# A change to a kernel

A Trainium2 kernel in raw Bass. Each change is traced through the code before it is run; then its result is given, and at the end why.

## The inputs

From the reference program:

~~~python
kernel_name = 'mk_cond_seq_d2_seqx_r4_4ecc62'
~~~

The reference program's inputs, by name, type and shape:

~~~text
x: float32 [16, 256, 256]
cond_1024: float32 [16, 256]
mask_BxS_bf1: bool [16, 256]
L0_cond_w_proj: float32 [512, 256]
L0_cond_b_proj: float32 [512]
L0_cond_rms_weight: float32 [256]
L1_cond_wq: float32 [256, 256]
L1_cond_bq: float32 [256]
L1_cond_wk: float32 [256, 256]
L1_cond_bk: float32 [256]
L1_cond_wv: float32 [256, 256]
L1_cond_bv: float32 [256]
L1_cond_wo: float32 [256, 256]
L1_cond_bo: float32 [256]
L1_cond_ln1_g: float32 [256]
L1_cond_ln1_b: float32 [256]
L1_cond_ada1_w: float32 [256, 512]
L1_cond_ada1_b: float32 [512]
L1_cond_ln2_g: float32 [256]
L1_cond_ln2_b: float32 [256]
L1_cond_ada2_w: float32 [256, 512]
L1_cond_ada2_b: float32 [512]
L1_cond_ff_w1: float32 [256, 1024]
L1_cond_ff_b1: float32 [1024]
L1_cond_ff_w2: float32 [1024, 256]
L1_cond_ff_b2: float32 [256]
~~~

## The kernel

This version passes the check below. Parts that the changes do not touch are left out, as marked.

~~~python
from contextlib import ExitStack
import numpy as np
import concourse.bass as bass
from concourse import mybir
F32 = mybir.dt.float32
F32R = mybir.dt.float32r
U8 = mybir.dt.uint8
ACT = mybir.ActivationFunctionType
ALU = mybir.AluOpType
AX = mybir.AxisListType
P = 128
NB, SEQ, D = 16, 256, 256
NH, HD = 16, 16
FF = 1024
NT = SEQ // P
KD = D // P
MF = FF // P
PAIRS = NH // 2
QUADS = NH // 4
STK = 64
VW = 32
EPS_RMS, EPS_LN, EPS_Q = 1e-6, 1e-5, 1e-5
ROUND = 1.5 * 2.0 ** 23
MASKED = 1e30
V_G, V_B, V_ADA, V_BV, V_F1, V_SPLIT, V_SEL = 0, 4, 8, 16, 18, 26, 27
V_ONE = V_SEL + NB
V_N = V_ONE + 1
R_QK, R_O, R_F, R_N = 0, 2 * D, 3 * D, 4 * D
SETUP_COND = 10
SETUP_WSUM = SETUP_COND + 1
SETUP_WQ = SETUP_WSUM + 2 * KD + 7
SETUP_EMB = SETUP_WQ + 4
SETUP_AFF = SETUP_EMB + 4
SETUP_ALL = SETUP_AFF + 6
PE_CT, PE_SUM, PE_EMB, PE_ADA, PE_BIAS = 1, 2, 3, 4, 5
def build(nc, x_in, cond, cond_t, mask, wproj_t, rows48, vecs, bias_row, rope, ident_in,
          wqkv_in, wo_in, ada1_in, ada2_in, w1_in, w2_in, out):
    with ExitStack() as ctx:
        def sb(name, shape, dt=F32):
            return ctx.enter_context(nc.sbuf_tensor(name, shape, dt))
        def pb(name, shape):
            return ctx.enter_context(nc.psum_tensor(name, shape, F32))
        def sem(name):
            return ctx.enter_context(nc.semaphore(name))
        X = sb("X", [P, NB * NT, D])
# ... lines 46 to 95 left out
        on = sb("on", [P, KD, SEQ])
        rbc = sb("rbc", [P, KD, SEQ])
        onf = sb("onf", [P, KD, SEQ])
        onT = sb("onT", [P, 2, KD, SEQ], F32R)
        mixed = nc.dram_tensor("mixed", (2, QUADS, P, SEQ), F32, kind="Internal").ap()
        rsums = nc.dram_tensor("rsums", (2, NH, SEQ), F32, kind="Internal").ap()
# ... lines 102 to 121 left out
        mb = [pb(f"mb{i}", [P, 512]) for i in range(3)]
# ... lines 123 to 132 left out
        sel_ready, ab_done = sem("sel_ready"), sem("ab_done")
        xt_done, h_f, h_hi, hT_ready = (sem(n) for n in ("xt_done", "h_f", "h_hi", "hT_ready"))
        qk_done, rotated, summed, hi_ready, tok_ready = (sem(n) for n in ("qk_done", "rotated", "summed", "hi_ready", "tok_ready"))
        tq_done = [sem("tq_done0"), sem("tq_done1")]
# ... lines 137 to 141 left out
        mix_put = [sem("mix_put0"), sem("mix_put1")]
        mix_in = [sem("mix_in0"), sem("mix_in1")]
        sums_in, rsum_ready, rsum_put, rsum_in = (sem(n) for n in ("sums_in", "rsum_ready", "rsum_put", "rsum_in"))
        on_f, on_hi, ont_ready = (sem(n) for n in ("on_f", "on_hi", "ont_ready"))
        wo_done, x2_ready = sem("wo_done"), sem("x2_ready")
        bn2_s, mv2_ready, rstd2_s, rstd2_ready, xh2_ready = (sem(n) for n in ("bn2_s", "mv2_ready", "rstd2_s", "rstd2_ready", "xh2_ready"))
        xt2_done, h2_f, h2_hi, h2T_ready, f1_done = (sem(n) for n in ("xt2_done", "h2_f", "h2_hi", "h2T_ready", "f1_done"))
        gelued, g_hi, g_ready, f2_done, y_ready = (sem(n) for n in ("gelued", "g_hi", "g_ready", "f2_done", "y_ready"))
        stored = [sem("stored0"), sem("stored1")]
        def ff_bank(m):
            return (s1, s2)[m // 4][:, m // 2 % 2, m % 2, :]
        def wait(eng, s, value):
            if not isinstance(value, int) or value > 0:
                eng.wait_ge(s, value)
        def pipeline(eng, iteration):
            for b in range(-3, 2):
                iteration(b, b % 2, b // 2)
            with eng.Fori(0, (NB - 5) // 2) as i:
                for u in range(2):
                    iteration(i * 2 + (2 + u), u, i + 1)
            for b in range(2 + (NB - 5) // 2 * 2, NB):
                iteration(b, b % 2, b // 2)
        def live(b):
            return not isinstance(b, int) or 0 <= b < NB
        def first(b):
            return isinstance(b, int) and b == -3
        def last(b):
            return isinstance(b, int) and b == NB - 1
        def feed_forward(eng, iteration):
            for n in range(1, 4):
                iteration(n, n % 2, n // 2)
            with eng.Fori(0, (NB - 5) // 2) as i:
                for u in range(2):
                    iteration(i * 2 + (4 + u), u, i + 2)
            for n in range(4 + (NB - 5) // 2 * 2, NB + 1):
                iteration(n, n % 2, n // 2)
        block = ctx.enter_context(nc.Block())
        def by(s, per, n):
            return lambda batch: (s, batch * per + n)
        USES = [(0, 1, by(stk_ready[1], 4, 1)), (1, 1, by(stk_ready[1], 4, 2)),
                (2, 1, by(stk_ready[1], 4, 3)), (0, 1, by(stk_ready[1], 4, 4)),
                (1, 0, by(mrow_ready, 2, 2)), (2, 3, by(x1_ready, 1, 1)),
                (0, 2, by(rotated, 2, 1)), (1, 2, by(rotated, 2, 2)),
                (2, 1, by(mrow_ready, 2, 1)),
                (0, 1, by(v_ready, 1, 1)),
                (1, 2, by(stk_ready[0], 4, 1)), (2, 2, by(stk_ready[0], 4, 2)),
                (0, 2, by(stk_ready[0], 4, 3)), (1, 2, by(stk_ready[0], 4, 4)),
                (2, -1, by(x2_ready, 1, 1)), (1, 3, by(h_f, 1, 1))]
        (U_STK1, U_MT1, U_AB, U_QK, U_MT0, U_V, U_STK0, U_WO, U_XT) = (
            (0, 1, 2, 3), 4, 5, (6, 7), 8, 9, (10, 11, 12, 13), 14, 15)
        x2_bank0 = s1[:, 0].rearrange("p t n -> p (t n)")
        def bank(k):
            return mb[USES[k][0]]
        def bank_free(eng, b, k):
            m = USES[k][0]
            while True:
                b, k = (b, k - 1) if k else (b - 1, len(USES) - 1)
                if isinstance(b, int) and b < -3:
                    return
                if USES[k][0] == m and live(b + USES[k][1]):
                    break
            s, value = USES[k][2](b + USES[k][1])
            wait(eng, s, value)
        @block.sync
        def _(sp):
# ... lines 207 to 219 left out
            def load_x(b, par):
                sp.dma_start(X[:, bass.ds(b * NT, NT), :],
                             x_in[bass.ds(b * SEQ, SEQ), :].rearrange("(t p) n -> p t n", p=P)).then_inc(x_loaded[par], 16)
# ... lines 223 to 231 left out
            def maxima_to_stacks(par, u):
                for j in range(2):
                    sp.dma_start(qst[STK * j:STK * j + 1, par, 4 * u:4 * u + 4, :].bitcast(F32),
                                 mrow[32 * u + 4 * j:32 * u + 4 * j + 4, :].bitcast(F32)).then_inc(max_in[u], 16)
            def put_mixed(n, par, c):
                if live(n):
                    wait(sp, ot_ready, 4 * n + 2 * c + 2)
                    sp.dma_start(mixed[par, 2 * c:2 * c + 2].rearrange("g p n -> p g n"),
                                 oT[:, par, 2 * c:2 * c + 2, :]).then_inc(mix_put[c], 16)
                    for g in (2 * c, 2 * c + 1):
                        sp.dma_start(sums[32 * g:32 * g + 32, :], oT[HD:P:VW, par, g, :]).then_inc(sums_in, 16)
            def get_mixed(n, par, c):
                if live(n):
                    wait(sp, mix_put[c], 16 * (n + 1))
                    wait(sp, on_f, n)
                    rows = mixed[par, 2 * c:2 * c + 2].rearrange("g (j r) n -> (g j) r n", r=VW)
                    sp.dma_start(on[:, c, :], rows[:, 0:HD, :]).then_inc(mix_in[c], 16)
            def put_rsum(n, par):
                if live(n):
                    wait(sp, rsum_ready, n + 1)
                    sp.dma_start(rsums[par].rearrange("h (k n) -> (h k) n", k=8), rsum[:]).then_inc(rsum_put, 16)
            def get_rsum(n, par):
                if live(n):
                    wait(sp, rsum_put, 16 * (n + 1))
                    for c in range(KD):
                        rows = rsums[par, 8 * c:8 * c + 8].rearrange("h (o n) -> h o n", o=1)
                        sp.dma_start(rbc[:, c, :], rows.to_broadcast([8, HD, SEQ])).then_inc(rsum_in, 16)
            def iteration(b, par, hb):
                put_mixed(b - 1, 1 - par, 1)
                if live(b):
                    wait(sp, mrow_ready, 2 * b + 2)
                    maxima_to_stacks(par, 1)
                get_mixed(b - 1, 1 - par, 1)
                if live(b) and live(b + 4):
                    wait(sp, x_loaded[par], (hb + 2) * 16)
                    load_x(b + 4, par)
                put_rsum(b - 1, 1 - par)
                get_rsum(b - 1, 1 - par)
                if live(b + 1):
                    wait(sp, mrow_ready, 2 * b + 3)
                    maxima_to_stacks(1 - par, 0)
                put_mixed(b, par, 0)
                get_mixed(b, par, 0)
            pipeline(sp, iteration)
            put_mixed(NB - 1, 1, 1)
            get_mixed(NB - 1, 1, 1)
            put_rsum(NB - 1, 1)
            get_rsum(NB - 1, 1)
            def store(n, par, hn):
                if live(n - 1):
                    wait(sp, y_ready, n)
                    sp.dma_start(out[bass.ds((n - 1) * SEQ, SEQ), :].rearrange("(t p) n -> p t n", p=P),
                                 yout[:, 1 - par]).then_inc(stored[1 - par], 16)
            feed_forward(sp, store)
            for s in stored:
                sp.wait_ge(s, 16 * NB // 2)
        @block.gpsimd
        def _(pool):
# ... lines 290 to 294 left out
            g.memset(eps_rms[:], EPS_RMS).then_inc(zeroed, 1)
            g.memset(eps_ln[:], EPS_LN).then_inc(zeroed, 1)
            g.memset(nmax[:], 0.0).then_inc(zeroed, 1)
            g.memset(tok[:].bitcast(F32), 0.0).then_inc(zeroed, 1)
            g.memset(val[:], 0.0).then_inc(zeroed, 1)
            pool.wait_ge(zeroed, 9)
            g.memset(tok[:, :, 0, :, 1:2].bitcast(F32), 1.0).then_inc(zeroed, 1)
            g.memset(tok[:, :, 1, :, 0:1].bitcast(F32), 1.0).then_inc(zeroed, 1)
            pool.wait_ge(zeroed, 11)
            def on_lower(n):
                if live(n):
                    wait(pool, on_hi, n + 1)
                    g.tensor_tensor(onT[:, 1], onf[:], onT[:, 0].bitcast(F32), ALU.subtract).then_inc(ont_ready, 1)
            def iteration(b, par, hb):
                f, s, l = b + 2, b + 1, b + 3
                def inverse_rms():
                    if live(l):
                        wait(pool, squared, l + 1)
                        g.tensor_tensor(ss2[:], ss[:], eps_rms[:], ALU.add).then_inc(rin_s, 1)
                        wait(pool, rin_s, l + 1)
                        wait(pool, scaled, l)
                        g.tensor_tensor(rin[:], ss2[:], neg_half[:, 0:NT], ALU.pow).then_inc(rin_ready, 1)
                if live(l):
                    wait(pool, ab_done, l)
                    g.tensor_copy(sel_b[:], vec[0:48, bass.ds(l + V_SEL, 1)].to_broadcast([48, P])).then_inc(sel_ready, 1)
                if first(b):
                    inverse_rms()
                if live(f):
                    wait(pool, h_hi, f + 1)
                    g.tensor_tensor(hT[:, par, 1], hf[:], hT[:, par, 0].bitcast(F32), ALU.subtract).then_inc(hT_ready, 1)
                def add_bo():
                    if live(f):
                        if isinstance(f, int) and f == 0:
                            pool.wait_ge(bias_ready, 1)
                        wait(pool, xh_ready, f + 1)
                        x1 = X[:, bass.ds(f * NT, NT), :]
                        g.tensor_tensor(x1, x1, bias_sb[:, 0:1, :].to_broadcast([P, NT, D]), ALU.add).then_inc(bo_added, 1)
                early = isinstance(b, int) and b < 0
                if not early:
                    add_bo()
                if not first(b):
                    inverse_rms()
                def add(t):
                    if live(f):
                        wait(pool, rotated, 2 * f + t + 1)
                        wait(pool, hi_ready, 2 * (f - 1) + t + 1)
                        g.tensor_tensor(qk[:, t, :], rot[:, t, 0, :], rot[:, t, 1, :], ALU.add).then_inc(summed, 1)
                if live(s):
                    wait(pool, pv_done, 4 * b)
                    for t in range(NT):
                        m = g.tensor_copy(val[:, 1 - par, t, :, HD:HD + 1],
                                          mask_f[:, bass.ds(s, 1), t:t + 1].to_broadcast([P, NH, 1]))
                    m.then_inc(vmask_ready, 1)
                add(0)
                add(1)
                if first(b):
                    for n, (w, raw) in enumerate(((wqkv[:], wqkv_raw), (wo[:], wo_raw), (w2[:], w2_raw))):
                        pool.wait_ge(act_setup, n + 1)
                        g.tensor_tensor(w[:, 1], raw, w[:, 0].bitcast(F32), ALU.subtract).then_inc(pool_setup, 1)
                def lower(t):
                    if live(f):
                        wait(pool, hi_ready, 2 * f + t + 1)
                        slots = tok[:, t].rearrange("p a h (s e) -> p a h s e", e=HD)
                        src = qk[:, t, :].rearrange("p (a h e) -> p a h e", a=2, e=HD)
                        g.tensor_tensor(slots[:, 0, :, 3, :], src[:, 0], slots[:, 0, :, 1, :].bitcast(F32), ALU.subtract)
                        g.tensor_tensor(slots[:, 1, :, 2, :], src[:, 1], slots[:, 1, :, 1, :].bitcast(F32), ALU.subtract)
                        g.tensor_copy(slots[:, 1, :, 0, 1:2],
                                      mask_b[:, bass.ds(f, 1), t:t + 1].to_broadcast([P, NH, 1])).then_inc(tok_ready, 1)
                lower(0)
                lower(1)
                if live(l):
                    wait(pool, mv_ready, l + 1)
                    g.tensor_tensor(var2[:], mv[:, :, 1], eps_ln[:], ALU.add).then_inc(rstd_s, 1)
                    wait(pool, rstd_s, l + 1)
                    wait(pool, xh_ready, l)
                    g.tensor_tensor(rstd[:], var2[:], neg_half[:], ALU.pow).then_inc(rstd_ready, 1)
                if early:
                    add_bo()
                if last(b):
                    rstd2(0)
                    pool.wait_ge(act_setup, 4)
                    g.tensor_tensor(w1[:, 1], w1_raw[:], w1[:, 0].bitcast(F32), ALU.subtract).then_inc(pool_setup, 1)
                    h2_lower(0, 0)
                on_lower(b - 1)
                if last(b):
                    rstd2(1)
            pool.wait_ge(ld["small"], 16 * 6)
            def rstd2(n):
                if live(n):
                    wait(pool, mv2_ready, n + 1)
                    g.tensor_tensor(var2[:], mv[:, :, 1], eps_ln[:], ALU.add).then_inc(rstd2_s, 1)
                    wait(pool, rstd2_s, n + 1)
                    wait(pool, xh2_ready, n)
                    g.tensor_tensor(rstd[:], var2[:], neg_half[:], ALU.pow).then_inc(rstd2_ready, 1)
            def h2_lower(n, par):
                if live(n):
                    wait(pool, h2_hi, n + 1)
                    g.tensor_tensor(hT[:, par, 1], hf[:], hT[:, par, 0].bitcast(F32), ALU.subtract).then_inc(h2T_ready, 1)
            def g_lower(n, par, i):
                if live(n):
                    wait(pool, g_hi, 4 * n + i + 1)
                    m = slice(2 * i, 2 * i + 2)
                    g.tensor_tensor(g_l[:, par, m, :], g_f[i], g_h[:, par, m, :].bitcast(F32), ALU.subtract).then_inc(g_ready, 1)
            def add_b2(n):
                if live(n):
                    wait(pool, xh2_ready, n + 1)
                    x2 = X[:, bass.ds(n * NT, NT), :]
                    g.tensor_tensor(x2, x2, bias_sb[:, 1:2, :].to_broadcast([P, NT, D]), ALU.add).then_inc(b2_added, 1)
            def ff_iteration(n, par, hn):
                rstd2(n + 1)
                g_lower(n, par, 0)
                g_lower(n, par, 1)
                h2_lower(n + 1, 1 - par)
                g_lower(n, par, 2)
                add_b2(n - 1)
                g_lower(n, par, 3)
            pipeline(pool, iteration)
            h2_lower(1, 1)
            g_lower(0, 0, 0)
            g_lower(0, 0, 1)
            on_lower(NB - 1)
            g_lower(0, 0, 2)
            g_lower(0, 0, 3)
            feed_forward(pool, ff_iteration)
        @block.scalar
        def _(act):
            def exp(b, p):
                if live(b):
                    wait(act, s2_done, 8 * b + p + 1)
                    if p % 2 == 0:
                        wait(act, pv_done, 4 * b + p // 2 - 1)
                    nc.scalar.activation(prob[:, (p // 2) % 2, 2 * (p % 2):2 * (p % 2) + 2].rearrange("p j t n -> p (j t n)"),
                                         s2[:].rearrange("p j t n -> p (j t n)"), ACT.Exp,
                                         scale=1.0 / float(np.sqrt(HD))).then_inc(exped, 1)
            def mix_out(b, par, g):
                if live(b):
                    wait(act, pv_done, 4 * b + g + 1)
                    if g == 0:
                        for put in mix_put:
                            wait(act, put, 16 * (b - 1))
                        wait(act, sums_in, 16 * QUADS * (b - 1))
                    nc.scalar.copy(oT[:, par, g, :], po[:, 0:SEQ]).then_inc(ot_ready, 1)
            def stack(n, par, u, w):
                if live(n):
                    t, keys = w // 2, w % 2
                    src = bank((U_STK0, U_STK1)[u][w])[:].rearrange("p (i n) -> p i n", i=4)
                    wait(act, tq_done[u], 4 * n + w + 1)
                    wait(act, s2_done, 8 * (n - 2) + 4 * (u + 1))
                    nc.scalar.copy((qst, kst)[keys][:, par, 4 * u:4 * u + 4, t * P:(t + 1) * P], src).then_inc(stk_ready[u], 1)
            def hi(f, t):
                if live(f):
                    wait(act, summed, 2 * f + t + 1)
                    wait(act, tq_done[1], 4 * (f - 1) + 2 * t + 2)
                    slots = tok[:, t].rearrange("p a h (s e) -> p a h s e", e=HD)
                    src = qk[:, t, :].rearrange("p (a h o e) -> p a h o e", a=2, o=1, e=HD)
                    nc.scalar.copy(slots[:, 0, :, 1:3, :], src[:, 0].to_broadcast([P, NH, 2, HD]))
                    nc.scalar.copy(slots[:, 1, :, 1:4:2, :],
                                   src[:, 1].to_broadcast([P, NH, 2, HD])).then_inc(hi_ready, 1)
            def affine2(n, src):
                if live(n):
                    wait(act, xt2_done, n + 1)
                    wait(act, h2T_ready, n)
                    for k in range(KD):
                        a = nc.scalar.activation(hf[:, k, :], src[:, k * SEQ:(k + 1) * SEQ], ACT.Identity,
                                                 bias=aff[:, 1, KD + k, bass.ds(n, 1)], scale=aff[:, 0, KD + k, bass.ds(n, 1)])
                    a.then_inc(h2_f, 1)
            def gelu(n, i):
                if live(n):
                    wait(act, f1_done, 4 * n + i + 1)
                    wait(act, g_ready, 4 * (n - 1) + i + 1)
                    for u in range(2):
                        m = 2 * i + u
                        a = nc.scalar.activation(g_f[i][:, u, :], ff_bank(m), ACT.Gelu, bias=vec[:, V_F1 + m:V_F1 + m + 1])
                    a.then_inc(gelued, 1)
            def ff_iteration(n, par, hn):
                gelu(n, 0)
                gelu(n, 1)
                affine2(n + 1, mb[1])
                gelu(n, 2)
                gelu(n, 3)
            def iteration(b, par, hb):
                f, s, l = b + 2, b + 1, b + 3
                if isinstance(b, int) and b == 0:
                    act.wait_ge(pool_setup, 3)
                exp(b, 0)
                mix_out(b - 1, 1 - par, 3)
                stack(s, 1 - par, 1, 0)
                stack(s, 1 - par, 1, 1)
                exp(b, 1)
                stack(s, 1 - par, 1, 2)
                stack(s, 1 - par, 1, 3)
                if live(l):
                    wait(act, x_loaded[1 - par], (hb + 2 + par) * 16)
                    wait(act, rin_ready, l)
                    for t in range(NT):
                        q = nc.scalar.activation(sq_junk[:, t, :], X[:, bass.ds(l * NT + t, 1), :].rearrange("p o n -> p (o n)"),
                                                 ACT.Square, scale=1.0 / float(np.sqrt(D)), accum_out=ss[:, t:t + 1])
                    q.then_inc(squared, 1)
                if first(b):
                    act.wait_ge(ld["wqkv"], 32)
                    nc.scalar.copy(wqkv[:, 0], wqkv_raw).then_inc(act_setup, 1)
                    nc.scalar.copy(wo[:, 0], wo_raw).then_inc(act_setup, 1)
                    act.wait_ge(ld["w2"], 16)
                    nc.scalar.copy(w2[:, 0], w2_raw).then_inc(act_setup, 1)
                    act.wait_ge(dve_setup, SETUP_AFF)
                exp(b, 2)
                if last(b):
                    affine2(0, x2_bank0)
                exp(b, 3)
                mix_out(b, par, 0)
                hi(f, 0)
                exp(b, 4)
                hi(f, 1)
                exp(b, 5)
                mix_out(b, par, 1)
                stack(f, par, 0, 0)
                stack(f, par, 0, 1)
                exp(b, 6)
                stack(f, par, 0, 2)
                stack(f, par, 0, 3)
                exp(b, 7)
                mix_out(b, par, 2)
                if last(b + 1):
                    act.wait_ge(ld["w1"], 16)
                    act.wait_ge(tq_done[1], 4 * NB)
                    nc.scalar.copy(w1[:, 0], w1_raw[:]).then_inc(act_setup, 1)
                if last(b):
                    act.wait_ge(summed, 2 * NB)
                    act.wait_ge(tok_ready, 2 * NB)
                if live(l):
                    wait(act, xt_done, l + 1)
                    wait(act, hT_ready, l)
                    for k in range(KD):
                        a = nc.scalar.activation(hf[:, k, :], bank(U_XT)[:, k * SEQ:(k + 1) * SEQ], ACT.Identity,
                                                 bias=aff[:, 1, k, bass.ds(l, 1)], scale=aff[:, 0, k, bass.ds(l, 1)])
                    a.then_inc(h_f, 1)
            pipeline(act, iteration)
            affine2(1, mb[1])
# ... lines 533 to 539 left out
        def _(dve):
            v = nc.vector
            count = [0]
            def step(ins):
                count[0] += 1
                ins.then_inc(dve_setup, 1)
                dve.wait_ge(dve_setup, count[0])
# ... lines 547 to 585 left out
            def column(c, n):
                return vec[:, c:c + n].rearrange("p (m o) -> p m o", o=1).to_broadcast([P, n, NB])
# ... lines 588 to 593 left out
            def setup_rest():
                step(v.tensor_copy(brow_h, brow))
                step(v.scalar_tensor_tensor(out=brow_r[:], in0=brow_h.bitcast(F32), scalar=vec[:, V_SPLIT:V_SPLIT + 1], in1=brow,
                                            op0=ALU.mult, op1=ALU.add))
                dve.wait_ge(zeroed, 11)
                step(v.tensor_copy(ones_r[:], vec[:, V_ONE:V_ONE + 1].to_broadcast([P, P])))
                step(v.tensor_copy(mask_f[:], mask_u8[:]))
                step(v.tensor_scalar(mask_b[:], mask_f[:], -1.0, MASKED, ALU.add, ALU.mult))
                step(v.tensor_copy(bv_cols, vec[:, V_BV:V_BV + KD].rearrange("p (k o) -> p k o", o=1).to_broadcast([P, KD, P])))
                assert count[0] == SETUP_ALL
                dve.wait_ge(pool_setup, 3)
            def maxima(s, p):
                if live(s):
                    u, i = p // 4, p % 4
                    wait(dve, s1_done, 8 * s + p + 1)
                    if i == 0:
                        wait(dve, mt_done, 2 * (s - 1) + u + 1)
                    dst = nmax[:, u].rearrange("p t (j i) -> p j t i", i=4)
                    v.tensor_reduce(dst[:, 8 * u:8 * u + 2, :, i:i + 1], s1[:], AX.X, ALU.max, negate=True).then_inc(maxed, 1)
            def maxima_row(n, u):
                if live(n):
                    wait(dve, mt_done, 2 * n + u + 1)
                    wait(dve, max_in[u], 32 * n)
                    v.tensor_copy(mrow[32 * u:32 * u + 8, :], bank((U_MT0, U_MT1)[u])[32 * u:32 * u + 8, 0:SEQ]).then_inc(mrow_ready, 1)
            def rotate(f, t):
                if live(f):
                    src = bank(U_QK[t])[:].rearrange("p (h e) -> p h e", e=HD)
                    swap = bank(U_QK[t])[:].rearrange("p (h i two) -> p h i two", i=HD // 2, two=2)[:, :, :, ::-1]
                    wait(dve, qk_done, 2 * f + t + 1)
                    wait(dve, summed, 2 * (f - 1) + t + 1)
                    v.tensor_tensor(rot[:, t, 0, :].rearrange("p (h e) -> p h e", e=HD), src,
                                    rope_sb[:, 0, t:t + 1, :].to_broadcast([P, 2 * NH, HD]), ALU.mult)
                    v.tensor_tensor(rot[:, t, 1, :].rearrange("p (h i two) -> p h i two", i=HD // 2, two=2), swap,
                                    rope_sb[:, 1, t:t + 1, :].rearrange("p o (i two) -> p o i two", two=2)
                                    .to_broadcast([P, 2 * NH, HD // 2, 2]), ALU.mult).then_inc(rotated, 1)
            def invert(n):
                if live(n):
                    wait(dve, sums_in, 16 * QUADS * (n + 1))
                    wait(dve, rsum_put, 16 * n)
                    v.reciprocal(rsum[:], sums[:]).then_inc(rsum_ready, 1)
            def normalise(n):
                if live(n):
                    for c in range(KD):
                        wait(dve, mix_in[c], 16 * (n + 1))
                    wait(dve, rsum_in, 16 * KD * (n + 1))
                    wait(dve, ont_ready, n)
                    v.tensor_tensor(onf[:], on[:], rbc[:], ALU.mult).then_inc(on_f, 1)
            def on_upper(n):
                if live(n):
                    wait(dve, on_f, n + 1)
                    wait(dve, wo_done, n)
                    v.tensor_copy(onT[:, 0], onf[:]).then_inc(on_hi, 1)
            def residual(n):
                if live(n):
                    wait(dve, wo_done, n + 1)
                    wait(dve, bo_added, n + 1)
                    x2 = X[:, bass.ds(n * NT, NT), :]
                    v.tensor_tensor(x2, bank(U_WO)[:].rearrange("p (t n) -> p t n", t=NT), x2, ALU.add).then_inc(x2_ready, 1)
            def iteration(b, par, hb):
                f, s, l = b + 2, b + 1, b + 3
                if live(f):
                    wait(dve, h_f, f + 1)
                    wait(dve, v_done, f - 1)
                    v.tensor_copy(hT[:, par, 0], hf[:]).then_inc(h_hi, 1)
                maxima(s, 0)
                if last(b):
                    norm2(0)
                residual(b - 2)
                maxima(s, 1)
                maxima_row(b, 1)
                maxima(s, 2)
                ab = bank(U_AB)[:].rearrange("p (ab o n) -> p ab o n", ab=2, o=1)
                if live(l):
                    wait(dve, rin_ready, l + 1)
                    wait(dve, ab_done, l + 1)
                    for t in range(NT):
                        x1 = X[:, bass.ds(l * NT + t, 1), :]
                        a = v.scalar_tensor_tensor(out=x1, in0=x1, scalar=rin[:, t:t + 1], in1=ab[:, 0],
                                                   op0=ALU.mult, op1=ALU.mult)
                    a.then_inc(scaled, 1)
                    wait(dve, scaled, l + 1)
                    x1 = X[:, bass.ds(l * NT, NT), :]
                    v.tensor_tensor(x1, x1, ab[:, 1].to_broadcast([P, NT, D]), ALU.add).then_inc(x1_ready, 1)
                if isinstance(f, int) and f == 0:
                    dve.wait_ge(pe_setup, PE_BIAS)
                    v.tensor_copy(bias_sb[:].rearrange("p a n -> p (a n)"),
# ... lines 680 to 688 left out
                if live(s):
                    wait(dve, v_done, s + 1)
                    wait(dve, pv_done, 4 * b)
                    for t in range(NT):
                        a = v.tensor_scalar(val[:, 1 - par, t, :, 0:HD],
                                            bank(U_V)[:, t * D:(t + 1) * D].rearrange("p (h e) -> p h e", e=HD),
                                            mask_f[:, bass.ds(s, 1), t], None, ALU.mult)
                    a.then_inc(v_ready, 1)
                maxima(s, 5)
                if live(l):
                    wait(dve, x1_ready, l + 1)
                    v.tensor_copy(wait_pad[:], ident[:, 0:1])
                    for t in range(NT):
                        a = v.bn_stats(bn[:, t, :], X[:, bass.ds(l * NT + t, 1), :].rearrange("p o n -> p (o n)"))
                    a.then_inc(bn_s, 1)
                    wait(dve, bn_s, l + 1)
                    v.tensor_copy(wait_pad[:], ident[:, 0:1])
                    for t in range(NT):
                        a = v.bn_aggr(mv[:, t, :], bn[:, t, :])
                    a.then_inc(mv_ready, 1)
                normalise(b - 1)
                maxima(s, 6)
                on_upper(b - 1)
                if last(b):
                    norm2(1)
                if live(l):
                    wait(dve, rstd_ready, l + 1)
                    wait(dve, xt_done, l)
                    for t in range(NT):
                        a = v.tensor_scalar(xh[:, t, :], X[:, bass.ds(l * NT + t, 1), :].rearrange("p o n -> p (o n)"),
                                            mv[:, t, 0:1], rstd[:, t:t + 1], ALU.subtract, ALU.mult)
                    a.then_inc(xh_ready, 1)
                if first(b):
                    setup_rest()
                maxima(s, 7)
            def h2_upper(n, par):
                if live(n):
                    wait(dve, h2_f, n + 1)
                    wait(dve, f1_done, 4 * (n - 1))
                    v.tensor_copy(hT[:, par, 0], hf[:]).then_inc(h2_hi, 1)
            def norm2(n):
                if live(n):
                    for t in range(NT):
                        a = v.bn_stats(bn[:, t, :], X[:, bass.ds(n * NT + t, 1), :].rearrange("p o n -> p (o n)"))
                    a.then_inc(bn2_s, 1)
                    wait(dve, bn2_s, n + 1)
                    v.tensor_copy(wait_pad[:], ident[:, 0:1])
                    for t in range(NT):
                        a = v.bn_aggr(mv[:, t, :], bn[:, t, :])
                    a.then_inc(mv2_ready, 1)
                    wait(dve, rstd2_ready, n + 1)
                    wait(dve, xt2_done, n)
                    for t in range(NT):
                        a = v.tensor_scalar(xh[:, t, :], X[:, bass.ds(n * NT + t, 1), :].rearrange("p o n -> p (o n)"),
                                            mv[:, t, 0:1], rstd[:, t:t + 1], ALU.subtract, ALU.mult)
                    a.then_inc(xh2_ready, 1)
            def g_upper(n, par, i):
                if live(n):
                    if i == 0:
                        wait(dve, f2_done, n - 1)
                    wait(dve, gelued, 4 * n + i + 1)
                    v.tensor_copy(g_h[:, par, 2 * i:2 * i + 2, :], g_f[i]).then_inc(g_hi, 1)
            def ff_iteration(n, par, hn):
                norm2(n + 1)
                if isinstance(n, int) and n == 1:
                    residual(NB - 1)
                g_upper(n, par, 0)
                g_upper(n, par, 1)
                h2_upper(n + 1, 1 - par)
                g_upper(n, par, 2)
                g_upper(n, par, 3)
                if live(n - 1):
                    wait(dve, f2_done, n)
                    wait(dve, b2_added, n)
                    wait(dve, stored[1 - par], (hn - 1 + par) * 16)
                    v.tensor_tensor(yout[:, 1 - par], mb[2 * (1 - par)][:].rearrange("p (t n) -> p t n", t=NT),
                                    X[:, bass.ds((n - 1) * NT, NT), :], ALU.add).then_inc(y_ready, 1)
            pipeline(dve, iteration)
            h2_upper(1, 1)
            residual(NB - 2)
            invert(NB - 1)
            dve.wait_ge(s2_done, 8 * NB)
            g_upper(0, 0, 0)
            g_upper(0, 0, 1)
            normalise(NB - 1)
            on_upper(NB - 1)
            g_upper(0, 0, 2)
            g_upper(0, 0, 3)
            dve.wait_ge(summed, 2 * NB)
            feed_forward(dve, ff_iteration)
        @block.tensor
        def _(pe):
            def mm(o, lhs, rhs, start=True, stop=True):
                return nc.tensor.matmul(o, lhs, rhs, start=start, stop=stop, skip_group_check=True)
            def mm3(o, lhs, rhs, start=True, stop=True):
                mm(o, lhs[0], rhs[0], start, False)
                mm(o, lhs[0], rhs[1], False, False)
                return mm(o, lhs[1], rhs[0], False, stop)
            pe.wait_ge(ld["ident"], 16)
            pe.wait_ge(dve_setup, SETUP_COND)
            for k in range(KD):
                a = nc.tensor.transpose(mb[0][:, k * NB:(k + 1) * NB], cq16[:, k * P:(k + 1) * P], ident[0:NB, 0:NB])
            a.then_inc(pe_setup, 1)
            pe.wait_ge(zeroed, 3)
            pe.wait_ge(dve_setup, SETUP_WSUM)
            mm(mb[1][:, 0:1], all_ones[:], w_st[:, 0:1]).then_inc(pe_setup, 1)
            pe.wait_ge(ld["ada"], 48)
            for n in range(2):
                if n == 1:
                    pe.wait_ge(dve_setup, SETUP_WQ)
                    for k in range(KD):
                        a = mm(mb[2][0:48, :], cqT[:, k, :], wpq[:, k, :], k == 0, k == KD - 1)
                    a.then_inc(pe_setup, 1)
                for m in range(4):
# ... lines 803 to 808 left out
            def scores(b, par, p):
                if live(b):
                    if p % 4 == 0:
                        wait(pe, max_in[p // 4], 32 * (b + 1))
                    wait(pe, exped, 8 * b + p)
                    for t in range(NT):
                        for j in range(2):
                            r = slice(STK * j, STK * (j + 1))
                            a = mm(s2[:, j, t, :], kst[r, par, p, t * P:(t + 1) * P], qst[r, par, p, :])
                    a.then_inc(s2_done, 1)
# ... lines 819 to 830 left out
            def mix(b, par, g):
                if live(b):
                    wait(pe, exped, 8 * b + 2 * g + 2)
                    if g == 0:
                        wait(pe, v_ready, b + 1)
                        wait(pe, vmask_ready, b + 1)
                    wait(pe, ot_ready, 4 * b + g)
                    for t in range(NT):
                        for j in range(4):
                            a = mm(po[VW * j:VW * (j + 1), 0:SEQ], val[:, par, t, 4 * g + j, :], prob[:, g % 2, j, t, :],
                                   t == 0, t == NT - 1)
                    a.then_inc(pv_done, 1)
            def stack(b, n, u, w):
                if live(n):
                    t, keys, k = w // 2, w % 2, (U_STK0, U_STK1)[u][w]
                    if u == 0 and keys == 0:
                        wait(pe, tok_ready, 2 * n + t + 1)
                    bank_free(pe, b, k)
                    src = tok[:, t, keys].rearrange("p (i j) s -> p i (j s)", j=2).bitcast(F32)
                    for i in range(4):
                        a = nc.tensor.transpose(bank(k)[:, i * P:(i + 1) * P], src[:, 4 * u + i, :], ident[:])
                    a.then_inc(tq_done[u], 1)
            def maxima_t(b, n, u):
                if live(n):
                    k = (U_MT0, U_MT1)[u]
                    wait(pe, maxed, 8 * n + 4 * (u + 1))
                    bank_free(pe, b, k)
                    for t in range(NT):
                        a = nc.tensor.transpose(bank(k)[:, t * P:(t + 1) * P], nmax[:, u, t, :], ident[:])
                    a.then_inc(mt_done, 1)
            def project_qk(b, f, par, t):
                if live(f):
                    if isinstance(f, int) and f == 0 and t == 0:
                        pe.wait_ge(dve_setup, SETUP_ALL)
                        rows = s1[:, 0].rearrange("p t n -> p (t n)")
# ... lines 866 to 870 left out
                    if t == 0:
                        wait(pe, hT_ready, f + 1)
                    bank_free(pe, b, U_QK[t])
                    for k in range(KD):
                        mm3(bank(U_QK[t])[:], [hT[:, par, a, k, t * P:(t + 1) * P] for a in (0, 1)],
                            [wqkv[:, a, k, 0:2 * D] for a in (0, 1)], k == 0, False)
                    mm(bank(U_QK[t])[:], ones_r[:], brow_r[:, R_QK:R_QK + 2 * D], False, True).then_inc(qk_done, 1)
            def project_v(b, s, par):
                if live(s):
                    bank_free(pe, b, U_V)
                    for t in range(NT):
                        for k in range(KD):
                            a = mm3(bank(U_V)[:, t * D:(t + 1) * D], [hT[:, par, a, k, t * P:(t + 1) * P] for a in (0, 1)],
                                    [wqkv[:, a, k, 2 * D:3 * D] for a in (0, 1)], k == 0, k == KD - 1)
                    a.then_inc(v_done, 1)
            def project_out(b, n):
                if live(n):
                    wait(pe, ont_ready, n + 1)
                    bank_free(pe, b, U_WO)
                    for t in range(NT):
                        o = bank(U_WO)[:, t * D:(t + 1) * D]
                        for k in range(KD):
                            a = mm3(o, [onT[:, a, k, t * P:(t + 1) * P] for a in (0, 1)], [wo[:, a, k, :] for a in (0, 1)],
                                    k == 0, k == KD - 1)
                    a.then_inc(wo_done, 1)
            def rows_ab(b, l):
                if live(l):
                    wait(pe, sel_ready, l + 1)
                    bank_free(pe, b, U_AB)
                    mm(bank(U_AB)[:], sel_b[:], emb_r[:]).then_inc(ab_done, 1)
            def x_t(b, l):
                if live(l):
                    wait(pe, xh_ready, l + 1)
                    bank_free(pe, b, U_XT)
                    for k in range(KD):
                        for t in range(NT):
                            a = nc.tensor.transpose(bank(U_XT)[:, k * SEQ + t * P:k * SEQ + (t + 1) * P],
                                                    xh[:, t, k * P:(k + 1) * P], ident[:])
                    a.then_inc(xt_done, 1)
            def iteration(b, par, hb):
                f, s, l, odd = b + 2, b + 1, b + 3, 1 - par
                def attend(p):
                    scores(b, par, p)
                    scores_for_max(s, odd, p)
                    if p == 0:
                        mix(b - 1, odd, 3)
                    elif p % 2 == 0:
                        mix(b, par, p // 2 - 1)
                    if last(b) and p >= 5 and p < 7:
                        pe.wait_ge(pool_setup, 4)
                        ff1(0, 0, p - 5)
                attend(0)
                stack(b, s, 1, 0)
                stack(b, s, 1, 1)
                attend(1)
                stack(b, s, 1, 2)
                stack(b, s, 1, 3)
                maxima_t(b, b, 1)
                if last(b):
                    x2_t(0, x2_bank0)
                attend(2)
                rows_ab(b, l)
                project_qk(b, f, par, 0)
                attend(3)
                project_qk(b, f, par, 1)
                attend(4)
                maxima_t(b, s, 0)
                project_v(b, s, odd)
                attend(5)
                stack(b, f, 0, 0)
                stack(b, f, 0, 1)
                attend(6)
                stack(b, f, 0, 2)
                stack(b, f, 0, 3)
                attend(7)
                project_out(b, b - 1)
                x_t(b, l)
                if last(b):
                    x2_t(1, mb[1])
            def x2_t(n, dst):
                if live(n):
                    wait(pe, xh2_ready, n + 1)
                    wait(pe, h2_f, n)
                    for k in range(KD):
                        for t in range(NT):
                            a = nc.tensor.transpose(dst[:, k * SEQ + t * P:k * SEQ + (t + 1) * P],
                                                    xh[:, t, k * P:(k + 1) * P], ident[:])
                    a.then_inc(xt2_done, 1)
            def ff1(n, par, i):
                if live(n):
                    if i == 0:
                        wait(pe, h2T_ready, n + 1)
                    wait(pe, gelued, 4 * (n - 1) + i + 1)
                    for m in (2 * i, 2 * i + 1):
                        for k in range(KD):
                            a = mm3(ff_bank(m), [w1[:, a, k, m * P:(m + 1) * P] for a in (0, 1)],
                                    [hT[:, par, a, k, :] for a in (0, 1)], k == 0, k == KD - 1)
                    a.then_inc(f1_done, 1)
            def ff2(n, par, t, half):
                if live(n):
                    if t == 0:
                        wait(pe, g_ready, 4 * n + 2 * half + 2)
                        if half == 0:
                            wait(pe, y_ready, n - 1)
                    o = mb[2 * par][:, t * D:(t + 1) * D]
                    for m in range(4 * half, 4 * half + 4):
                        a = mm3(o, [g[:, par, m, t * P:(t + 1) * P] for g in (g_h, g_l)], [w2[:, a, m, :] for a in (0, 1)],
                                m == 0, m == MF - 1)
                    if half and t:
                        a.then_inc(f2_done, 1)
            def ff_iteration(n, par, hn):
                for i in range(4):
                    ff1(n, par, i)
                    if isinstance(n, int) and n == 1:
                        if i == 1:
                            project_out(NB, NB - 1)
                        elif i == 2:
                            pe.wait_ge(x2_ready, NB)
                    ff2(n - 1, 1 - par, i // 2, i % 2)
                    if i == 1:
                        x2_t(n + 1, mb[1])
            pipeline(pe, iteration)
            mix(NB - 1, 1, 3)
            ff1(0, 0, 2)
            ff1(0, 0, 3)
            feed_forward(pe, ff_iteration)
def kernel(**inputs):
    import concourse.bacc as _bacc
    from concourse.bass_utils import run_bass_kernel_spmd as _run
    a = {k: np.ascontiguousarray(v) for k, v in inputs.items()}
    def columns(v):
        return v.reshape(-1, P).T
    inv_freq = (np.float32(1.0) / np.float32(10000.0) ** (np.arange(HD // 2, dtype=np.float32) / np.float32(HD // 2))).astype(np.float32)
    freqs = np.arange(SEQ, dtype=np.float32)[:, None] * inv_freq[None, :]
    cos = np.repeat(np.cos(freqs), 2, axis=1)
    sin = np.repeat(np.sin(freqs), 2, axis=1)
# ... lines 1007 to 1039 left out
    for name, v in ins.items():
        arrays[f"in_{name}"] = v = np.ascontiguousarray(v)
        args.append(nc.dram_tensor(f"in_{name}", v.shape, mybir.dt.from_np(v.dtype), kind="ExternalInput").ap())
    args.append(nc.dram_tensor("out_0", (NB * SEQ, D), F32, kind="ExternalOutput").ap())
# ... lines 1044 to 1047 left out
~~~

## The check

Each version is built for the chip and then run in the instruction-level simulator with its race detector on. The run must end, and the outputs must be finite and agree with the reference within bounds. A version can fail by a data race, a semaphore race, a deadlock, NaN or inf, wrong values, a read of memory that it has not written, or a refusal by the build. The simulator fills memory that was never written with NaN and refuses most reads of bytes that still belong to an earlier tile. The race detector takes semaphore waits and drains, with what follows from them, as order. Queue order serves between TensorE's matmuls and transposes, except in the row-tile case below; on another engine it does not order a compute instruction's write after an earlier compute instruction's read, whatever the distance. It also counts as data races, when nothing orders them, two engines on one PSUM bank and 32-partition quadrant, reads included; two matmuls from different row tiles of one tiling mode into one bank and quadrant; and two Pool instructions in which different Q7 cores both read or both write the same 16 partitions, the cores being counted from each operand's start partition. A wait on an engine's compute instruction covers its earlier compute instructions. Most reads of SBUF or PSUM bytes last written under another tensor's name are refused, padding included.

## Change 1, to the kernel above

~~~diff
--- before.py
+++ after.py
@@ -154,12 +154,12 @@
             if not isinstance(value, int) or value > 0:
                 eng.wait_ge(s, value)
         def pipeline(eng, iteration):
-            for b in range(-3, 2):
+            for b in range(-3, 4):
                 iteration(b, b % 2, b // 2)
-            with eng.Fori(0, (NB - 5) // 2) as i:
+            with eng.Fori(0, (NB - 8) // 2) as i:
                 for u in range(2):
-                    iteration(i * 2 + (2 + u), u, i + 1)
-            for b in range(2 + (NB - 5) // 2 * 2, NB):
+                    iteration(i * 2 + (4 + u), u, i + 2)
+            for b in range(4 + (NB - 8) // 2 * 2, NB):
                 iteration(b, b % 2, b // 2)
         def live(b):
             return not isinstance(b, int) or 0 <= b < NB
@@ -186,7 +186,7 @@
                 (0, 1, by(v_ready, 1, 1)),
                 (1, 2, by(stk_ready[0], 4, 1)), (2, 2, by(stk_ready[0], 4, 2)),
                 (0, 2, by(stk_ready[0], 4, 3)), (1, 2, by(stk_ready[0], 4, 4)),
-                (2, -1, by(x2_ready, 1, 1)), (1, 3, by(h_f, 1, 1))]
+                (2, -2, by(x2_ready, 1, 1)), (1, 3, by(h_f, 1, 1))]
         (U_STK1, U_MT1, U_AB, U_QK, U_MT0, U_V, U_STK0, U_WO, U_XT) = (
             (0, 1, 2, 3), 4, 5, (6, 7), 8, 9, (10, 11, 12, 13), 14, 15)
         x2_bank0 = s1[:, 0].rearrange("p t n -> p (t n)")
@@ -261,6 +261,7 @@
                 if live(b):
                     wait(sp, mrow_ready, 2 * b + 2)
                     maxima_to_stacks(par, 1)
+                get_mixed(b - 1, 1 - par, 0)
                 get_mixed(b - 1, 1 - par, 1)
                 if live(b) and live(b + 4):
                     wait(sp, x_loaded[par], (hb + 2) * 16)
@@ -271,9 +272,9 @@
                     wait(sp, mrow_ready, 2 * b + 3)
                     maxima_to_stacks(1 - par, 0)
                 put_mixed(b, par, 0)
-                get_mixed(b, par, 0)
             pipeline(sp, iteration)
             put_mixed(NB - 1, 1, 1)
+            get_mixed(NB - 1, 1, 0)
             get_mixed(NB - 1, 1, 1)
             put_rsum(NB - 1, 1)
             get_rsum(NB - 1, 1)
@@ -301,6 +302,13 @@
             g.memset(tok[:, :, 0, :, 1:2].bitcast(F32), 1.0).then_inc(zeroed, 1)
             g.memset(tok[:, :, 1, :, 0:1].bitcast(F32), 1.0).then_inc(zeroed, 1)
             pool.wait_ge(zeroed, 11)
+            def scale_mixed(n):
+                if live(n):
+                    for c in range(KD):
+                        wait(pool, mix_in[c], 16 * (n + 1))
+                    wait(pool, rsum_in, 16 * KD * (n + 1))
+                    wait(pool, ont_ready, n)
+                    g.tensor_tensor(onf[:], on[:], rbc[:], ALU.mult).then_inc(on_f, 1)
             def on_lower(n):
                 if live(n):
                     wait(pool, on_hi, n + 1)
@@ -345,6 +353,7 @@
                         m = g.tensor_copy(val[:, 1 - par, t, :, HD:HD + 1],
                                           mask_f[:, bass.ds(s, 1), t:t + 1].to_broadcast([P, NH, 1]))
                     m.then_inc(vmask_ready, 1)
+                on_lower(b - 2)
                 add(0)
                 add(1)
                 if first(b):
@@ -375,7 +384,7 @@
                     pool.wait_ge(act_setup, 4)
                     g.tensor_tensor(w1[:, 1], w1_raw[:], w1[:, 0].bitcast(F32), ALU.subtract).then_inc(pool_setup, 1)
                     h2_lower(0, 0)
-                on_lower(b - 1)
+                scale_mixed(b - 1)
                 if last(b):
                     rstd2(1)
             pool.wait_ge(ld["small"], 16 * 6)
@@ -405,14 +414,17 @@
                 g_lower(n, par, 0)
                 g_lower(n, par, 1)
                 h2_lower(n + 1, 1 - par)
+                if isinstance(n, int) and n == 1:
+                    on_lower(NB - 1)
                 g_lower(n, par, 2)
                 add_b2(n - 1)
                 g_lower(n, par, 3)
             pipeline(pool, iteration)
             h2_lower(1, 1)
+            on_lower(NB - 2)
             g_lower(0, 0, 0)
             g_lower(0, 0, 1)
-            on_lower(NB - 1)
+            scale_mixed(NB - 1)
             g_lower(0, 0, 2)
             g_lower(0, 0, 3)
             feed_forward(pool, ff_iteration)
@@ -631,24 +643,17 @@
                     wait(dve, sums_in, 16 * QUADS * (n + 1))
                     wait(dve, rsum_put, 16 * n)
                     v.reciprocal(rsum[:], sums[:]).then_inc(rsum_ready, 1)
-            def normalise(n):
-                if live(n):
-                    for c in range(KD):
-                        wait(dve, mix_in[c], 16 * (n + 1))
-                    wait(dve, rsum_in, 16 * KD * (n + 1))
-                    wait(dve, ont_ready, n)
-                    v.tensor_tensor(onf[:], on[:], rbc[:], ALU.mult).then_inc(on_f, 1)
             def on_upper(n):
                 if live(n):
                     wait(dve, on_f, n + 1)
                     wait(dve, wo_done, n)
                     v.tensor_copy(onT[:, 0], onf[:]).then_inc(on_hi, 1)
-            def residual(n):
+            def residual(n, src=None):
                 if live(n):
                     wait(dve, wo_done, n + 1)
                     wait(dve, bo_added, n + 1)
                     x2 = X[:, bass.ds(n * NT, NT), :]
-                    v.tensor_tensor(x2, bank(U_WO)[:].rearrange("p (t n) -> p t n", t=NT), x2, ALU.add).then_inc(x2_ready, 1)
+                    v.tensor_tensor(x2, (bank(U_WO) if src is None else src)[:].rearrange("p (t n) -> p t n", t=NT), x2, ALU.add).then_inc(x2_ready, 1)
             def iteration(b, par, hb):
                 f, s, l = b + 2, b + 1, b + 3
                 if live(f):
@@ -656,9 +661,10 @@
                     wait(dve, v_done, f - 1)
                     v.tensor_copy(hT[:, par, 0], hf[:]).then_inc(h_hi, 1)
                 maxima(s, 0)
+                residual(b - 3)
+                on_upper(b - 2)
                 if last(b):
                     norm2(0)
-                residual(b - 2)
                 maxima(s, 1)
                 maxima_row(b, 1)
                 maxima(s, 2)
@@ -706,9 +712,7 @@
                     for t in range(NT):
                         a = v.bn_aggr(mv[:, t, :], bn[:, t, :])
                     a.then_inc(mv_ready, 1)
-                normalise(b - 1)
                 maxima(s, 6)
-                on_upper(b - 1)
                 if last(b):
                     norm2(1)
                 if live(l):
@@ -750,10 +754,12 @@
                     v.tensor_copy(g_h[:, par, 2 * i:2 * i + 2, :], g_f[i]).then_inc(g_hi, 1)
             def ff_iteration(n, par, hn):
                 norm2(n + 1)
-                if isinstance(n, int) and n == 1:
-                    residual(NB - 1)
                 g_upper(n, par, 0)
                 g_upper(n, par, 1)
+                if isinstance(n, int) and n in (1, 2):
+                    residual(NB - 3 + n, mb[2 * (n % 2)])
+                if isinstance(n, int) and n == 1:
+                    on_upper(NB - 1)
                 h2_upper(n + 1, 1 - par)
                 g_upper(n, par, 2)
                 g_upper(n, par, 3)
@@ -765,13 +771,12 @@
                                     X[:, bass.ds((n - 1) * NT, NT), :], ALU.add).then_inc(y_ready, 1)
             pipeline(dve, iteration)
             h2_upper(1, 1)
-            residual(NB - 2)
+            residual(NB - 3)
+            on_upper(NB - 2)
             invert(NB - 1)
             dve.wait_ge(s2_done, 8 * NB)
             g_upper(0, 0, 0)
             g_upper(0, 0, 1)
-            normalise(NB - 1)
-            on_upper(NB - 1)
             g_upper(0, 0, 2)
             g_upper(0, 0, 3)
             dve.wait_ge(summed, 2 * NB)
@@ -883,12 +888,13 @@
                             a = mm3(bank(U_V)[:, t * D:(t + 1) * D], [hT[:, par, a, k, t * P:(t + 1) * P] for a in (0, 1)],
                                     [wqkv[:, a, k, 2 * D:3 * D] for a in (0, 1)], k == 0, k == KD - 1)
                     a.then_inc(v_done, 1)
-            def project_out(b, n):
+            def project_out(b, n, dst=None):
                 if live(n):
                     wait(pe, ont_ready, n + 1)
-                    bank_free(pe, b, U_WO)
-                    for t in range(NT):
-                        o = bank(U_WO)[:, t * D:(t + 1) * D]
+                    if dst is None:
+                        bank_free(pe, b, U_WO)
+                    for t in range(NT):
+                        o = (bank(U_WO) if dst is None else dst)[:, t * D:(t + 1) * D]
                         for k in range(KD):
                             a = mm3(o, [onT[:, a, k, t * P:(t + 1) * P] for a in (0, 1)], [wo[:, a, k, :] for a in (0, 1)],
                                     k == 0, k == KD - 1)
@@ -943,7 +949,7 @@
                 stack(b, f, 0, 2)
                 stack(b, f, 0, 3)
                 attend(7)
-                project_out(b, b - 1)
+                project_out(b, b - 2)
                 x_t(b, l)
                 if last(b):
                     x2_t(1, mb[1])
@@ -981,11 +987,12 @@
             def ff_iteration(n, par, hn):
                 for i in range(4):
                     ff1(n, par, i)
-                    if isinstance(n, int) and n == 1:
-                        if i == 1:
-                            project_out(NB, NB - 1)
-                        elif i == 2:
-                            pe.wait_ge(x2_ready, NB)
+                    if isinstance(n, int) and n in (1, 2) and i == 1:
+                        wait(pe, x2_ready, NB - 3 + n)
+                        wait(pe, y_ready, n - 1)
+                        project_out(NB, NB - 3 + n, mb[2 * par])
+                    if isinstance(n, int) and n in (2, 3) and i == 0:
+                        pe.wait_ge(x2_ready, NB - 3 + n)
                     ff2(n - 1, 1 - par, i // 2, i % 2)
                     if i == 1:
                         x2_t(n + 1, mb[1])
~~~

### Trace

1. Inventory, in diff order.
 - `pipeline`: b = -3..3 static, `Fori(0, 4)` for b = 4..11, then 12..15 static.
 - `USES[14]`: bank 2's `x2_ready` use moves from offset -1 to -2.
 - SP: `get_mixed(.., 0)` moves from the end of iteration b to iteration b+1 (and the tail); touches `mixed`, `on`, `mix_put[0]`, `mix_in[0]`.
 - Pool: `scale_mixed` takes over `onf = on * rbc` and `on_f` from DVE; `on_lower` runs a batch later (b-2), with changes in the tail and in ff n=1.
 - DVE: `normalise` removed; `residual(b-3)` and `on_upper(b-2)` go after `maxima(s, 0)`; `residual` gets `src`; tail and ff n=1,2 changed.
 - PE: `project_out` gets `dst`; runs for b-2; batches 14 and 15 run in ff n=1,2 into `mb[2*par]`, with waits on `x2_ready` and `y_ready`.

2. Loop split. Are the symbolic iterations all live? For b = 4..11, `b-3` is at least 1 and `b+4` at most 15. Parity is u because 4 is even, and `i + 2` equals b//2 (b=4 gives 2, b=11 gives 5). Static b=12 follows. `live()` returning True for symbolic b is correct at both ends.

3. `USES[14]` with bank 2. At iteration b, k=14 carries n=b-2, and `residual(n)` raises `x2_ready` to n+1 = batch+1. In iteration b the first user of bank 2 is `stack(s,1,2)` (k=2), which walks back to (b-1, 14) and waits for `x2_ready` b-2. That is `residual(b-3)`, in DVE iteration b after `maxima(s, 0)`. It needs `wo_done` b-2, given by PE in iteration b-1, and s1 scores from `attend(0)`, which precede k=2 on PE. First trip: b=3 waits 1, from `residual(0)`. At b=15, k=2..13 of bank 2 are dead, so `project_out(13)` waits for (14,14): `x2_ready` 13, `residual(12)`, DVE iteration 15. No cycle here.

4. SP hunk: may `on` or `mixed` be overwritten early? `get_mixed(n, c)` waits `on_f` n, the multiply of n-1, before writing `on[:, c]`. `rbc` is loaded later on SP, so behind the same wait. `mixed[par]` is rewritten by put n+2. Half 0 goes at the end of iteration n+2, after `get_mixed(n+1, .)` waited `on_f` n+1; that multiply waited `mix_in[c]` 16(n+1). Half 1 is later still. `rsums` has the same cover through `rsum_in`.

5. DMA counts. The Trainium skill (DMA page) warns that two DMAs in flight on one semaphore can meet a partial wait. `put_mixed(b, 0)` now follows `get_mixed(b-1, 0)`, which waited `mix_put[0]` 16b, so puts do not overlap. `mix_in[0]` fills are separated by `on_f`, itself behind the full count. `sums_in` of batch n-1 is complete before batch n's half 0, through `rsum_ready` n waited in `put_rsum`. No ambiguous increment is found.

6. `onf` on Pool. `scale_mixed(n)` writes `onf`, whose readers for batch n-1 are `on_upper(n-1)` and `on_lower(n-1)`. It waits `ont_ready` n; `on_lower(n-1)` itself waited `on_hi` n. Both reads are closed. For the read after write, `on_upper(n)` waits `on_f` n+1, and `on_lower(n)` waits `on_hi` n+1, raised after it: a semaphore path back to Pool, as the skill's GPSIMD page requires across Pool instructions when cores differ. All operands are fp32 SBUF on 128 partitions, an elementwise multiply, legal on Pool.

7. `onT`. `on_upper(n)` waits `wo_done` n: `project_out(n-1)` has finished reading, and it had waited `ont_ready` n, so `on_lower(n-1)` has finished too. `on_lower(n)` sits behind `on_hi`. `project_out(n)` waits `ont_ready` n+1. Every reuse is ordered.

8. Cycle in a middle trip, b=6? DVE `on_upper(4)` waits `on_f` 5, `scale_mixed(4)` at the end of Pool iteration 5. That needs SP iteration 5's gets (`on_f` 4, Pool iteration 4) and `put_rsum(4)` (`rsum_ready` 5). The `invert` call inside `iteration` is in left-out lines; it is untouched, and the old `normalise(b-1)` needed it earlier in the same iteration. Pool's other waits in iteration 5 (`on_hi` 4, `hi_ready`, `mv_ready` among them) come from iteration 5 or earlier. Pool iteration 6's `on_lower(4)` before `add(0)` needs only `on_hi` 5, raised early in DVE iteration 6. All dependencies point backwards.

9. Last iteration, b=15. DVE runs `on_upper(13)` before `norm2(0)`, which waits `rstd2_ready` 1. Pool meets `on_lower(13)` before `rstd2(0)`, so it is served first. `scale_mixed(14)` precedes `rstd2(1)`, needed by `norm2(1)` after `maxima(s, 6)`. Its rsum DMAs need `maxima_row(15,1)`, after `norm2(0)`, and `invert(14)`, by step 8 earlier than `norm2(1)`. No loop.

10. Tail. DVE: `residual(13)` has `wo_done` 14 from PE iteration 15; `on_upper(14)` has `on_f` 15. Pool: `on_lower(14)`, two `g_lower`, then `scale_mixed(15)` waiting `ont_ready` 15 and the SP tail, whose gets wait `on_f` 15, already given. `invert(15)` waits `sums_in` 1024, fed after `mix(15,1,3)`. `g_lower(0,0,2)` behind it is needed only by `ff2(0,.)` half 1. `mix` does not wait for it.

11. ff n=1, PE i=1: `wait(pe, x2_ready, 14)` is `residual(13)`'s read of `mb[2]`; `y_ready` 0 is skipped; `project_out(16, 14, mb[2])` has `ont_ready` 15. Meanwhile `ff2(0)` uses `mb[0]`, a different bank, so the zero-region rule of the skill's PSUM page does no harm between groups. DVE reads `mb[2 * (1 % 2)]` = `mb[2]`: match, `x2_ready` 15. `on_upper(15)` has `on_f` 16 and `wo_done` 15; Pool's `on_lower(15)` gives `ont_ready` 16.

12. ff n=2: i=0 waits `x2_ready` 15 before `ff2(1)` writes `mb[2]`. At i=1, `y_ready` 1 frees `mb[0]` after the yout read. It depends on `f2_done` 1 and `b2_added` 1, both from n=1. `project_out(16, 15, mb[0])` is read by `residual(15, mb[0])`, `x2_ready` 16. n=3, i=0 waits 16 before `ff2(2)` touches `mb[0]`. DVE reaches `residual(15)` after `gelued` 10, which needs `f1_done` 10, issued by PE before the projection. No cycle.

13. Later reads of X: `norm2(14)` and `norm2(15)` come at n=13, 14, after PE waited `x2_ready` 15 and 16 and DVE waited on PE. `norm2(0)` reads a batch finished at b=3. All 16 residuals run: 0..12 in the loop, 13 in the tail, 14 and 15 in ff.

14. One open point: the bodies that place `yout`, `g_h`, `g_l` and `g_f` are left out. `onT` and `wo` now live until ff n=2, past the first `yout` write. No printed line aliases them; `on`, `rbc`, `onf` and `onT` are plain separate tensors.

15. Weighing: no fault follows from the printed lines. The riskiest new access is `project_out(15)` into `mb[0]` between two ff2 uses, closed by `wait(pe, y_ready, n - 1)` before it and `pe.wait_ge(x2_ready, NB - 3 + n)` after it. Expected: the run ends with correct values. The residual doubt is the unseen aliasing of step 14.

Verdict before the run: it passes the check (chance of passing: 83 in 100).

### Result

The version passed the check. It also gave the right result on a Trainium2 chip.

## Why change 1 passed

A near version deadlocked:

~~~text
DeadlockException: Deadlock detected!
simulate(): machine quiescent with 28 timeline(s) still parked — deadlock:
  core 0 I-2051: parked on SemWait { wait: SyncWait { sync_type: semaphore, id: 149, ant_name: Some("s2_done"), wait_mode: sem_ge_imm, wait_value: Some(123), wait_reg: None }, receive_overhead_ns: 4 }
  core 0 I-3205: parked on SemWait { wait: SyncWait { sync_type: semaphore, id: 172, ant_name: Some("rstd2_ready"), wait_mode: sem_ge_imm, wait_value: Some(1), wait_reg: None }, receive_overhead_ns: 7 }
[cut]
~~~

From that version to this one:

~~~diff
--- before.py
+++ after.py
@@ -662,8 +662,8 @@
                     v.tensor_copy(hT[:, par, 0], hf[:]).then_inc(h_hi, 1)
                 maxima(s, 0)
+                residual(b - 3)
+                on_upper(b - 2)
                 if last(b):
                     norm2(0)
-                residual(b - 3)
-                on_upper(b - 2)
                 maxima(s, 1)
                 maxima_row(b, 1)
~~~

The easiest place to break is the last DVE iteration, b = 15. `norm2(0)` waits for `rstd2_ready` 1, which Pool raises in `rstd2(0)`. In the same Pool iteration `on_lower(b - 2)`, batch 13, now stands earlier and waits for `on_hi` 14. Only DVE's `on_upper(13)` raises that value. The line `on_upper(b - 2)`, placed before `if last(b): norm2(0)`, keeps the order sound: DVE serves Pool before it blocks on Pool.

The near version had `norm2(0)` first. DVE then waited for `rstd2_ready` 1, Pool for `on_hi` 14, and `on_upper(13)` sat behind `norm2(0)`. The message prints the first wait: I-3205 on `rstd2_ready`, value 1. The part shown, which is cut, does not include Pool's wait; that half comes from the code. I-2051, on `s2_done` 123, is likely ACT's `exp(15, 2)`, since 8·15 + 2 + 1 = 123. PE issues those scores after `x2_t(0, x2_bank0)`, which waits for `xh2_ready` 1 from `norm2(0)`, so it is a consequence.

The deciding rule comes from the code: each engine meets its waits in program order, so the increment Pool needs must precede DVE's wait on Pool.

The trace in hindsight. Step 9 decided it: `on_upper(13)` before `norm2(0)`, and Pool's `on_lower(13)` before `rstd2(0)`. The near version's deadlock confirms that this order matters.

Step 10 is false where it says `g_lower(0,0,2)` "is needed only by `ff2(0,.)` half 1": `gelu(1, 2)` also waits for `g_ready` 4·0 + 2 + 1 = 3, which that call raises. No cycle follows, since `scale_mixed(15)` does not depend on `gelu(1, 2)`.

Steps 8 and 9 rest on the left-out place of `invert`, inferred from where `normalise` stood. Step 14's aliasing doubt rests on left-out lines; the simulator pass with the race detector and the right result on the chip show no harm from it.

To carry over. When a helper on one engine is delayed by a batch and so moves ahead of another wait there, check the special calls of the last iteration: the partner engine must raise the increment that helper needs before it blocks on anything this engine issues later.
